# A change to a kernel

A Trainium2 kernel in raw Bass. Each change is traced through the code before it is run; then its result is given, and at the end why.

## The inputs

From the reference program:

~~~python
kernel_name = 'mk_gnn_resnorm_d4_gnn_r8_6271f7'
~~~

The reference program's inputs, by name, type and shape:

~~~text
x: float32 [6250, 64]
src: int32 [200000]
dst: int32 [200000]
edge_attr_16: float32 [200000, 16]
edge_attr_32: float32 [200000, 32]
edge_weight: float32 [200000]
L0_gnn_W_edge: float32 [2, 64, 16]
L0_gnn_b_edge: float32 [2, 64]
L0_gnn_W_pre: float32 [2, 64, 192]
L0_gnn_b_pre: float32 [2, 64]
L0_gnn_W_post: float32 [2, 64, 1024]
L0_gnn_b_post: float32 [2, 64]
L0_gnn_W_lin: float32 [2, 64, 64]
L0_gnn_b_lin: float32 [2, 64]
L0_gnn_bn_gamma: float32 [2, 64]
L0_gnn_bn_beta: float32 [2, 64]
L3_gnn_mW1: float32 [160, 128]
L3_gnn_mb1: float32 [128]
L3_gnn_mW2: float32 [128, 64]
L3_gnn_mb2: float32 [64]
L3_gnn_uW1: float32 [128, 128]
L3_gnn_ub1: float32 [128]
L3_gnn_uW2: float32 [128, 64]
L3_gnn_ub2: float32 [64]
~~~

## The kernel

This version passes the check below. Parts that the changes do not touch are left out, as marked.

~~~python
import numpy as np
import concourse.bass as bass
from concourse import mybir
from contextlib import ExitStack
N, E, F, FE16, FE32, HID = 6250, 200000, 64, 16, 32, 128
P = 128
NB = -(-N // P)
NP = NB * P
TG = 16
GE = TG * P
NI = -(-E // (2 * GE))
NG = 2 * NI
EP = NG * GE
NT = EP // P
SUB = 4
SE = GE // SUB
ST = TG // SUB
D4 = 4
NGR = NP // D4
GB = P // D4
AW = NB * D4
STEPS = 2 * NG * TG
SG = TG
SC = -(-STEPS // P)
SPARE = TG
BLK = GB * AW
BIG = 1.7e38
AVG = float(np.log(17.0))
EPS = 1e-5
CB = 7
NC4 = -(-NB // 4)
KINDS = ["pna", "pna", "mlp"]
NPASS = len(KINDS)
W_OF = {"pna": 4 * F, "mlp": HID}
assert NT + NGR <= STEPS + 1
def before(per_pass):
    out = [0]
# ... lines 38 to 44 stand in the diff
MIDS = {"pna": 4, "mlp": 1}
# ... lines 46 to 56 stand in the diff
SQRTS = [("log",)] + [(n, l, c) for l in (0, 1) for n, m in (("agg", NB // CB), ("bn", 1)) for c in range(m)] \
    + [("ln", 0), ("norm",), ("ln", 1), ("ln", 2), ("ln", 3)]
ORD = {s: n + 1 for n, s in enumerate(SQRTS)}
def build(nc, inp, out):
    f32, bf16, i32 = mybir.dt.float32, mybir.dt.bfloat16, mybir.dt.int32
    ALU, ACT, AX = mybir.AluOpType, mybir.ActivationFunctionType, mybir.AxisListType.X
    ctx = ExitStack()
    with ctx:
        def sb(name, shape, dt=f32):
            return ctx.enter_context(nc.sbuf_tensor(name, shape, dt))
# ... lines 67 to 73 stand in the diff
        same_d = nc.dram_tensor("same_d", (SC * P + 1,), f32).ap()
        dest_d = nc.dram_tensor("dest_d", (SC * P,), i32).ap()
        group_d = nc.dram_tensor("group_d", ((NGR + SPARE) * P, AW), f32).ap()
        scan_d = {k: nc.dram_tensor(f"scan_{k}", (EP, w), f32).ap() for k, w in W_OF.items()}
        scan_store = {k: v.rearrange("(g p t) w -> g p (t w)", p=P, t=TG) for k, v in scan_d.items()}
        arena = sb("arena", [P, NB * 4 * F])
        ident = sb("ident", [P, P])
        lim_buf = sb("lim_buf", [P, 2 * SE])
        ones = sb("ones", [P, P])
        down = lim_buf[:, 0:P]
        corner = lim_buf[:, P:2 * P]
        sgn = sb("sgn", [P, 1])
        nid = sb("nid", [P, NB])
        valid = sb("valid", [P, NB])
        cnt = sb("cnt", [P, NB])
        nz = sb("nz", [P, NB])
# ... lines 90 to 93 left out
        eidx = sb("eidx", [P, NB], i32)
        cur = sb("cur", [P, NB, F])
        acc = sb("acc", [P, NB, F])
        tmp = sb("tmp", [P, NB, F])
        adst = sb("adst", [P, NB, F])
        xt = sb("xt", [F, NP])
# ... lines 100 to 106 stand in the diff
        same = sb("same", [P, 2, SG])
        attr = sb("attr", [FE32, 2, GE])
        gat = sb("gat", [P, 2 * GE])
        mid = sb("mid", [P, 4 * SE])
        dest = sb("dest", [1, 2, SG], i32)
        stage = sb("stage", [P, 2, 4, AW])
# ... lines 113 to 119 stand in the diff
        igrp = ints[0:NB, 288:288 + GB]
        lim = lim_buf[:, :].rearrange("p (r n) -> p r n", r=2)
        qm = mid[:, 0:4 * SE].rearrange("p (r k n) -> p r k n", r=2, k=2)
        proj = [sb(f"proj{l}", [F, 2 * F]) for l in range(2)]
        projb = [sb(f"projb{l}", [1, 2 * F]) for l in range(2)]
# ... lines 125 to 130 left out
        p3 = sb("p3", [F, 2 * HID])
        p3b = sb("p3b", [1, 2 * HID])
        w1c = sb("w1c", [FE32, HID])
        w2 = sb("w2", [HID, F])
        u1a = sb("u1a", [F, HID])
        u1b = sb("u1b", [F, HID])
        ub1 = sb("ub1", [HID, 1])
        u2 = sb("u2", [HID, F])
        ps = ctx.enter_context(nc.psum_tensor("ps", [P, 8, 512], f32))
        rows_out = {k: arena[:, 0:2 * TG * w].rearrange("p (q n) -> p q n", q=2) for k, w in W_OF.items()}
        scan = arena[:, 8192:12288].rearrange("p (k n) -> p k n", k=2)
        ugat = arena[:, 4096:8192].rearrange("p (q t f) -> p q t f", q=2, f=HID)
        gat_m = gat[:, :].rearrange("p (q t f) -> p q t f", q=2, f=HID)
# ... lines 144 to 149 stand in the diff
        ends = {k: arena[:, 0:NB * w].rearrange("p (b w) -> p b w", w=w) for k, w in W_OF.items()}
        agg = gat[:, 0:CB * 5 * F].rearrange("p (b c) -> p b c", c=5 * F)
        aggt = gat[:, CB * 5 * F:CB * 5 * F + 6 * P].rearrange("p (r k n) -> p r k n", r=2, k=3)
        vu = arena[:, 0:NB * 2 * HID].rearrange("p (b w) -> p b w", w=2 * HID)
        used = [0]
        def carve(rows, *free):
            n = int(np.prod(free))
            part = mid[0:rows, used[0]:used[0] + n]
            used[0] += n
            return part.rearrange("p (k n) -> p k n", k=free[0]) if len(free) > 1 else part
        dcur = arena[:, 0:NT].bitcast(i32)
        dprev = arena[:, NT:2 * NT].bitcast(i32)
        keep0 = keep[:, 0, 0:NT]
        lasti = arena[:, 2 * NT:3 * NT].bitcast(i32)
        lastf = arena[:, 3 * NT:4 * NT]
        lcmp = arena[:, 4 * NT:5 * NT]
        drow = arena[:, 0:NP].rearrange("p (b n) -> p b n", n=P).bitcast(i32)
        dcmp = arena[:, NP:2 * NP].rearrange("p (b n) -> p b n", n=P)
        tcount = st1
        tidx = carve(P, NB).bitcast(i32)
        pdst = arena[:, 0:SC * P].rearrange("p (c n) -> p c n", n=P)
        psrc = arena[:, SC * P:2 * SC * P].rearrange("p (c n) -> p c n", n=P)
        pw = arena[:, 2 * SC * P:3 * SC * P].rearrange("p (c n) -> p c n", n=P)
        in_group = tmp[:, 0:NB // 2 * 2, :].rearrange("p (b r) f -> p b (r f)", r=2)
        pblk = gat[:, 0:SC * P].rearrange("p (c n) -> p c n", n=P)
        slotf = arena[:, 0:NGR]
        scmp = arena[:, NGR:2 * NGR]
        slots = arena[:, 2 * NGR:3 * NGR].bitcast(i32)
# ... lines 178 to 215 left out
        ld = [sem(f"group_loaded{q}") for q in range(2)]
        gt = [[sem(f"gathered{q}_{s}") for s in range(SUB)] for q in range(2)]
# ... lines 218 to 229 left out
        same_ok = sem("same_group_made")
        same_st = sem("same_group_stored")
        hot = sem("one_hots_made")
        bld = sem("pair_products")
        acd = sem("pair_rows_added")
# ... lines 235 to 241 stand in the diff
        lnp = sem("block_product")
        ltc = sem("block_product_kept")
        lbt = sem("block_product_turned")
        go_pe = sem("block_turns_begun")
        lnc = sem("block_rows_copied")
        lxr = sem("propagation_input_ready")
        zt = sem("turned")
        md = sem("mid_ready")
        scn = sem("scanned")
# ... lines 251 to 255 left out
        staged = sem("indices_staged")
        go = sem("group_gathers_begun")
        go_sp = sem("group_fetches_begun")
# ... lines 259 to 264 left out
        tab = sem("table_stored")
# ... lines 266 to 288 left out
        def reach(eng, s, base, rel):
            if isinstance(rel, int):
                rel = max(rel, 0)
                if base + rel == 0:
                    return
            eng.wait_ge(s, rel + base)
# ... lines 295 to 315 left out
        def _(sp):
            sp.dma_start(dcur, inp["dst_pad"][1:1 + EP].rearrange("(p n) -> p n", p=P)).then_inc(ld_d, 16)
            sp.dma_start(dprev, inp["dst_pad"][0:EP].rearrange("(p n) -> p n", p=P)).then_inc(ld_d, 16)
            sp.dma_start(lasti, inp["dst_last"].partition_broadcast(P)).then_inc(ld_d, 16)
            def w(dst, src):
                wl.append(1)
                sp.dma_start(dst, src).then_inc(ld_w, 16)
# ... lines 323 to 347 left out
            sp.dma_start(keep_d.rearrange("g n -> (g n)").rearrange("(p n) -> p n", p=P), keep0).then_inc(keep_st, 16)
# ... lines 349 to 352 left out
            sp.dma_start(slots[:, :], ends_d.partition_broadcast(P)).then_inc(slot_ld, 16)
# ... lines 354 to 366 left out
            def store_pairs(k, g, s, q):
                n = SUB * g + s
                reach(sp, acd, PR0[k], 4 * (n + 1))
                sp.sem_inc(go_sp, 1)
                for m in range(4):
                    v = sp.value_load(dest[0:1, q, 4 * s + m:4 * s + m + 1], min_val=0, max_val=(NGR + SPARE - 1) * P)
                    sp.dma_start(group_d[bass.ds(v, P), :], stage[:, s % 2, m, :]).then_inc(ast[s % 2], 16)
            for k, kind in enumerate(KINDS):
                if k == 2:
# ... lines 376 to 385 stand in the diff
                                         group_d[0:NGR * P, :].rearrange("(n g p) w -> n p g w", g=GB, p=P)[
                                             b, :, :, :]).then_inc(ablk_ld[(r + j) % 2], 16)
                        blocks(sp, load_block)
# ... lines 389 to 401 stand in the diff
                        if kind == "pna":
                            sp.dma_start(attr[0:FE16, q, :], inp["a16_g"][g, :, :]).then_inc(ld[q], 16)
                            at = bass.ds(PR0[k] + g * SG, SG)
                            sp.dma_start(step_in[:, q, :, :], step_d[:, :, at]).then_inc(ld[q], 16)
                            sp.dma_start(same[:, q, :], same_d[at].partition_broadcast(P)).then_inc(ld[q], 16)
                            sp.dma_start(dest[:, q, :], dest_d[at].rearrange("(a n) -> a n", a=1)).then_inc(ld[q], 16)
# ... lines 408 to 416 stand in the diff
                if k == 1:
                    sp.wait_ge(bns, 3)
                    sp.dma_start(adst[:, :, :], inp["x"].rearrange("(b p) f -> p b f", p=P)).then_inc(xin, 16)
            sp.wait_ge(fin, 1)
            full = N // P
            sp.dma_start(out[0:full * P, :].rearrange("(b p) f -> p b f", p=P), acc[:, 0:full, :]).then_inc(outs, 16)
            sp.dma_start(out[full * P:N, :], acc[0:N - full * P, full, :]).then_inc(outs, 16)
            sp.wait_ge(outs, 32)
        @block.gpsimd
        def _(pool):
            pool.memset(ident[:, :], 0.0).then_inc(made, 1)
            pool.memset(ones[:, :], 1.0).then_inc(made, 1)
            pool.memset(lim_buf[:, 0:2 * P], 0.0).then_inc(made, 1)
# ... lines 430 to 435 left out
            pool.affine_select(out=ident[:, :], in_=ident[:, :], compare_op=ALU.not_equal, fill=1.0,
# ... lines 437 to 442 left out
            for b in range(NB):
                pool.indirect_dma_start(drow[:, b, :], None, inp["dst_tiles"],
                                        bass.IndirectOffsetOnAxis(ap=tidx[:, b:b + 1], axis=0)).then_inc(drow_ok, 16)
            pool.wait_ge(pair_ok, 1)
            for c in range(SC):
                for dst, src in ((pdst.bitcast(i32), "dst_tiles"), (psrc.bitcast(i32), "src_tiles"), (pw, "w_tiles")):
                    pool.indirect_dma_start(dst[:, c, :], None, inp[src], bass.IndirectOffsetOnAxis(
# ... lines 450 to 478 stand in the diff
                for b in range(NB):
                    pool.indirect_dma_start(ends[kind][:, b, :], None, scan_d[kind], bass.IndirectOffsetOnAxis(
                        ap=eidx[:, b:b + 1], axis=0)).then_inc(er, 16)
        @block.vector
        def _(dve):
            chain = [0]
            def link(ins):
                chain[0] += 1
                ins.then_inc(dch, 1)
                dve.wait_ge(dch, chain[0])
            dve.wait_ge(ld_d, 48)
            dve.tensor_tensor(keep0, dcur, dprev, ALU.is_equal).then_inc(keep_ok, 1)
# ... lines 491 to 497 left out
            link(dve.memset(p3b[:, 0:HID], 0.0))
            dve.wait_ge(made, 11)
            link(dve.tensor_copy(nid[:, :], inid))
            dve.tensor_copy(sid[:, :], isid)
            dve.tensor_copy(iota_c[:, :], icol)
            dve.tensor_copy(spare[:, :], isp)
            link(dve.tensor_copy(endg[:, :], igrp))
            link(dve.memset(stage[:, :, :, :], 0.0))
            link(dve.tensor_scalar(valid[:, :], nid[:, :], float(N), None, ALU.is_lt))
# ... lines 507 to 531 left out
            dve.tensor_scalar(st2[:, :], st1[:, :], 1.0, None, ALU.add).then_inc(rq, 1)
# ... lines 533 to 551 left out
            dve.tensor_tensor(gsm[:, :], gs[:, :], ps[:, 5, 0:SC], ALU.is_equal).then_inc(same_in, 1)
# ... lines 553 to 559 left out
            dve.tensor_scalar(desti[:, :], destf[:, :], float(P), None, ALU.mult).then_inc(dest_ok, 1)
# ... lines 561 to 586 left out
            dve.tensor_copy(psrc, psrc.bitcast(i32)).then_inc(pkey_ok, 1)
            def layer_norm(n, src, res):
                link(dve.reduce_sum(st1[:, :], src[:, :, :], AX))
                link(dve.tensor_scalar(st1[:, :], st1[:, :], 1.0 / F, None, ALU.mult))
                link(dve.tensor_tensor(src[:, :, :], src[:, :, :], bcast(st1[:, :], F), ALU.subtract))
                link(dve.tensor_tensor(tmp[:, :, :], src[:, :, :], src[:, :, :], ALU.mult))
                link(dve.reduce_sum(st2[:, :], tmp[:, :, :], AX))
                dve.tensor_scalar(st2[:, :], st2[:, :], 1.0 / F, EPS, ALU.mult, ALU.add).then_inc(rq, 1)
                dve.wait_ge(rs, ORD["ln", n])
                link(dve.reciprocal(st2[:, :], st2[:, :]))
                link(dve.tensor_tensor(res[:, :, :], src[:, :, :], bcast(st2[:, :], F), ALU.mult))
            def projection(k):
                for j in range(PJN[k]):
                    dve.wait_ge(pjp, PJ0[k] + j + 1)
                    if k == 2:
                        n = min(2, NB - 2 * j)
                        dve.tensor_copy(vu[:, 2 * j:2 * j + n, :], ps[:, 4 + j % 4, 0:n * 2 * HID].rearrange(
                            "p (b w) -> p b w", b=n)).then_inc(pjs, 1)
                    else:
                        n = min(4, NB - 4 * j)
                        v = ps[:, 4 + j % 4, 0:n * 2 * F].rearrange("p (b w) -> p b w", b=n)
                        dve.tensor_copy(tmp[:, 4 * j:4 * j + n, :], v[:, :, 0:F])
                        dve.tensor_copy(adst[:, 4 * j:4 * j + n, :], v[:, :, F:2 * F]).then_inc(pjs, 1)
                dve.wait_ge(pjs, PJ0[k] + PJN[k])
                dve.memset(st2[:, 0:1], 0.0).then_inc(tbr, 1)
            def one_hots(q, s):
                cols = step_in[:, q, :, 4 * s:4 * s + 4]
                dve.tensor_tensor(hot_l[:, s % 2, :, :], iota_c[:, 0:P].unsqueeze(1).broadcast_to([P, 4, P]),
                                  bcast(cols[:, 1, :], P), ALU.is_equal).then_inc(hot, 1)
# ... lines 616 to 621 stand in the diff
                        g = 2 * i + q
# ... lines 623 to 631 stand in the diff
                            reach(dve, scn, SC0[k], SCANS[kind] * n)
                            here = slice(s * SE, (s + 1) * SE)
                            last = (s * SE - 1) % GE
                            dve.tensor_tensor_scan(scan[:, 0, here], keep[:, q, here], data,
                                                   scan[:, 0, last:last + 1], ALU.mult, ALU.add).then_inc(scn, 1)
                            if kind == "pna":
                                dve.tensor_tensor_scan(scan[:, 1, here], lim[:, s % 2, :], qm[:, s % 2, 1, :],
                                                       scan[:, 1, last:last + 1], ALU.min, ALU.max).then_inc(scn, 1)
                                reach(dve, bld, ONE0[k], n + 1)
                                reach(dve, ast[s % 2], 128 * NG * k, 64 * (2 * g + s // 2))
                                for m in range(4):
                                    reach(dve, acd, PR0[k], 4 * n + m)
                                    last_row = stage[:, s % 2, m - 1, :] if m else stage[:, 1 - s % 2, 3, :]
                                    dve.scalar_tensor_tensor(
                                        out=stage[:, s % 2, m, :], in0=last_row,
                                        scalar=same[:, q, 4 * s + m:4 * s + m + 1],
                                        in1=ps[:, 2 + m // 2, (m % 2) * AW:(m % 2 + 1) * AW],
                                        op0=ALU.mult, op1=ALU.add).then_inc(acd, 1)
                turns(dve, body)
                dve.wait_ge(er, ER0[k + 1])
            def pna_nodes(l):
                e = ends["pna"]
                for c in range(NB // CB):
                    bs = slice(c * CB, (c + 1) * CB)
                    reach(dve, atp, NB * l, c * CB)
                    mean, mn, mx, std, ssum = (agg[:, :, f * F:(f + 1) * F] for f in range(5))
                    rd, z = bcast(rden[:, bs], F), bcast(nz[:, bs], F)
# ... lines 659 to 664 left out
                    dve.tensor_scalar(std, std, 0.0, EPS, ALU.max, ALU.add).then_inc(rq, 1)
# ... lines 666 to 671 left out
                    dve.tensor_tensor(ssum, mean, bcast(cnt[:, bs], F), ALU.mult).then_inc(agr, 1)
                    for b in range(c * CB, (c + 1) * CB):
# ... lines 674 to 678 left out
                        dve.scalar_tensor_tensor(out=acc[:, b, :], in0=o[:, 2 * F:3 * F], scalar=att[:, b:b + 1],
                                                 in1=acc[:, b, :], op0=ALU.mult, op1=ALU.add).then_inc(oms, 1)
                dve.wait_ge(oms, NB * (l + 1))
                v = valid[:, NB - 1:NB]
                dve.tensor_scalar(acc[:, NB - 1, :], acc[:, NB - 1, :], v, None, ALU.mult).then_inc(bns, 1)
                dve.wait_ge(bnp, 2 * l + 1)
                fold = ps[:, 0, 0:7 * F].rearrange("p (b f) -> p f b", f=F)
                link(dve.reduce_sum(mu[:, :], fold, AX))
                link(dve.tensor_scalar(mu[:, :], mu[:, :], 1.0 / N, None, ALU.mult))
                mub = mu[:, :].unsqueeze(1).broadcast_to([P, NB, F])
                link(dve.tensor_tensor(acc[:, :, :], acc[:, :, :], mub, ALU.subtract))
                link(dve.tensor_scalar(acc[:, NB - 1, :], acc[:, NB - 1, :], v, None, ALU.mult))
                dve.tensor_tensor(tmp[:, :, :], acc[:, :, :], acc[:, :, :], ALU.mult).then_inc(bns, 1)
                dve.wait_ge(bnp, 2 * l + 2)
                link(dve.reduce_sum(sd[:, :], fold, AX))
                dve.tensor_scalar(sd[:, :], sd[:, :], 1.0 / N, EPS, ALU.mult, ALU.add).then_inc(rq, 1)
                dve.wait_ge(rs, ORD["bn", l, 0])
                link(dve.reciprocal(sd[:, :], sd[:, :]))
                link(dve.tensor_tensor(sd[:, :], sd[:, :], gam[l][:, :], ALU.mult))
                sdb = sd[:, :].unsqueeze(1).broadcast_to([P, NB, F])
                bb = bet[l][:, :].unsqueeze(1).broadcast_to([P, NB, F])
                link(dve.tensor_tensor(acc[:, :, :], acc[:, :, :], sdb, ALU.mult))
                link(dve.tensor_tensor(acc[:, :, :], acc[:, :, :], bb, ALU.add))
                if l == 0:
                    dve.tensor_scalar(cur[:, :, :], acc[:, :, :], 0.0, None, ALU.max).then_inc(xr, 1)
                else:
                    link(dve.tensor_scalar(acc[:, :, :], acc[:, :, :], 0.0, None, ALU.max))
                    dve.wait_ge(xin, 16)
                    link(dve.tensor_tensor(acc[:, :, :], acc[:, :, :], adst[:, :, :], ALU.add))
                    layer_norm(0, acc, cur)
                    dve.memset(first_rows[:, :, F], 1.0).then_inc(lxr, 1)
                    dve.tensor_copy(first_rows[:, :, 0:F], cur[:, :, :]).then_inc(lxr, 1)
            dve.wait_ge(ld_w, 16 * len(wl))
            link(dve.memset(scan[:, :, GE - 1:GE], 0.0))
# ... lines 713 to 719 stand in the diff
            link(dve.reciprocal(norm[:, :], st2[:, :]))
            link(dve.tensor_tensor(acc[:, :, :], acc[:, :, :], cur[:, :, :], ALU.add))
            layer_norm(1, acc, cur)
            nb = bcast(norm[:, :], F)
            link(dve.tensor_copy(adst[:, :, :], cur[:, :, :]))
            dve.tensor_tensor(acc[:, :, :], cur[:, :, :], nb, ALU.mult).then_inc(lxr, 1)
            for j in (3, 4):
                dve.wait_ge(lnc, (j + 1) * NB)
                link(dve.tensor_tensor(tmp[:, :, :], tmp[:, :, :], nb, ALU.mult))
                link(dve.tensor_tensor(adst[:, :, :], adst[:, :, :], tmp[:, :, :], ALU.add))
                if j == 3:
                    dve.tensor_tensor(acc[:, :, :], tmp[:, :, :], nb, ALU.mult).then_inc(lxr, 1)
            link(dve.tensor_scalar(adst[:, :, :], adst[:, :, :], 1.0 / 3.0, None, ALU.mult))
            link(dve.tensor_tensor(adst[:, :, :], adst[:, :, :], cur[:, :, :], ALU.add))
            layer_norm(2, adst, cur)
# ... lines 735 to 740 stand in the diff
            link(dve.tensor_tensor(em, em, bcast(nz[:, :], HID), ALU.mult))
            dve.memset(st1[:, 0:1], 0.0).then_inc(agr, 1)
            for j, b, n in chunks(NB, 4):
                dve.wait_ge(m_a, j + 1)
                b2b = b2[:, :].unsqueeze(1).broadcast_to([P, n, F])
                link(dve.tensor_tensor(acc[:, b:b + n, :], b2b, bcast(cnt[:, b:b + n], F), ALU.mult))
                dve.tensor_tensor(acc[:, b:b + n, :], acc[:, b:b + n, :],
                                  ps[:, 1, 0:n * F].rearrange("p (b f) -> p b f", b=n), ALU.add).then_inc(m_as, 1)
                dve.wait_ge(m_o, j + 1)
                u2b = ub2[:, :].unsqueeze(1).broadcast_to([P, n, F])
                link(dve.tensor_tensor(acc[:, b:b + n, :], ps[:, 4, 0:n * F].rearrange("p (b f) -> p b f", b=n), u2b,
                                       ALU.add))
                dve.tensor_tensor(acc[:, b:b + n, :], acc[:, b:b + n, :], cur[:, b:b + n, :], ALU.add).then_inc(m_os, 1)
# ... lines 754 to 757 left out
        def _(act):
# ... lines 759 to 765 left out
            def evacuate(k, kind, g, s, q):
                w = W_OF[kind]
                n = SUB * g + s
# ... lines 769 to 772 left out
                if kind == "pna":
                    src = ps[:, 4 + 2 * (s % 2):6 + 2 * (s % 2), :].rearrange("p a n -> p (a n)")
                else:
                    src = ps[:, 4 + s, :]
                act.activation(o, src, ACT.Copy).then_inc(ev, 1)
                if s == SUB - 1:
                    reach(act, ev, ONE0[k], n + 1)
                    act.dma_start(scan_store[kind][g, :, :], rows_out[kind][:, q, 0:TG * w]).then_inc(st[q], 16)
# ... lines 781 to 845 left out
            for j, b, n in chunks(NB, 4):
                act.wait_ge(m_e, j + 1)
                act.activation(mid[:, 0:n * P], ps[:, 0, 0:n * P], ACT.Copy).then_inc(m_et, 1)
                act.wait_ge(m_t, j + 1)
                act.activation(mid[0:F, 512:512 + n * P], ps[0:F, 2, 0:n * P], ACT.Copy).then_inc(m_ts, 1)
                act.wait_ge(m_h, j + 1)
                act.activation(mid[:, 1024:1024 + n * P], ps[:, 3, 0:n * P], ACT.Relu, bias=ub1[:, 0:1]).then_inc(m_hs, 1)
            root(("ln", 3), st2[:, :])
        @block.tensor
        def _(pe):
            mm = pe.matmul
# ... lines 857 to 861 left out
            pe.transpose(ps[0:NB, 4, 0:P], ub[:, :], ident[:, :]).then_inc(ubp_ok, 1)
            pe.wait_ge(pair_ok, 1)
            mm(ps[:, 5, 0:SC], down, gs[:, :], start=True, stop=False)
            mm(ps[:, 5, 1:SC], corner, gs[:, 0:SC - 1], start=False, stop=True).then_inc(sh_ok, 1)
            pe.wait_ge(same_in, 1)
            pe.transpose(ps[0:SC, 6, P:2 * P], gs[:, :], ident[:, :])
            pe.transpose(ps[0:SC, 6, 0:P], gsm[:, :], ident[:, :]).then_inc(same_t, 1)
            for l in range(2):
# ... lines 870 to 875 left out
                for r in range(3):
                    for c in range(3):
# ... lines 878 to 880 left out
                        last = mm(o, wo[l][:, k0:k0 + m], wlt[l][:, :], start=True, stop=True)
                last.then_inc(wps, 1)
            pe.wait_ge(wcp, 2)
            pe.wait_ge(pkey_ok, 1)
            for c in range(SC):
                reach(pe, pair_s, 0, c - 3)
                for n, v in enumerate((pdst, psrc, pw)):
                    last = pe.transpose(ps[:, c % 4, n * P:(n + 1) * P], v[:, c, :], ident[:, :])
                last.then_inc(pair_t, 1)
            pe.wait_ge(pair_s, SC)
            def project(k):
                for j, b, n in chunks(NB, 4):
                    if j >= 4:
                        pe.wait_ge(xts, XT0[k] + j - 3)
                    for c in range(n):
                        last = pe.transpose(ps[0:F, j % 4, c * P:(c + 1) * P], cur[:, b + c, :], ident[:, :])
                    last.then_inc(xtp, 1)
                w, bias, m, per = (p3, p3b, 2 * HID, 2) if k == 2 else (proj[k], projb[k], 2 * F, 4)
                for j, b, n in chunks(NB, per):
# ... lines 900 to 902 left out
                    for c in range(n):
                        o = ps[:, 4 + j % 4, c * m:(c + 1) * m]
                        mm(o, xt[:, (b + c) * P:(b + c + 1) * P], w[:, :], start=True, stop=False)
                        last = mm(o, ones[0:1, :], bias[:, :], start=False, stop=True)
                    last.then_inc(pjp, 1)
            def pair_rows(k, g, s, q):
                if KINDS[k] != "pna":
                    return
                n = SUB * g + s
                reach(pe, hot, 5 * ONE0[k], 5 * (n + 1))
                reach(pe, acd, PR0[k], 4 * n)
                for m in range(4):
                    last = mm(ps[:, 2 + m // 2, (m % 2) * AW:(m % 2 + 1) * AW], hot_l[:, s % 2, m, :],
                              hot_r[:, s % 2, m, :], start=True, stop=True)
                last.then_inc(bld, 1)
            def turn_back(k, kind, g, s, q):
                n = SUB * g + s
                reach(pe, scn, SC0[k], SCANS[kind] * (n + 1))
                reach(pe, ev, ONE0[k], n - (1 if kind == "pna" else 3))
                w = W_OF[kind]
                for t in range(ST):
                    c0 = s * SE + t * P
                    if kind == "pna":
                        o = ps[:, 4 + 2 * (s % 2) + t // 2, (t % 2) * 256:(t % 2) * 256 + 256]
                        pe.transpose(o[:, 0:P], scan[:, 0, c0:c0 + P], ident[:, :])
                        last = pe.transpose(o[:, P:2 * P], scan[:, 1, c0:c0 + P], ident[:, :])
                    else:
                        last = pe.transpose(ps[:, 4 + s, t * w:(t + 1) * w], scan[0:w, 0, c0:c0 + P], ident[0:w, 0:w])
                last.then_inc(bt, 1)
            def edges(k, kind):
# ... lines 933 to 954 stand in the diff
                            behind(i, q, s, 2, lambda *at: turn_back(k, kind, *at))
                turns(pe, body)
                pair_rows(k, NG - 1, SUB - 1, 1)
                for s in (SUB - 2, SUB - 1):
                    turn_back(k, kind, NG - 1, s, 1)
            for l in range(2):
# ... lines 961 to 963 left out
                edges(l, "pna")
                for b in range(NB):
# ... lines 966 to 969 left out
                    for c in range(3):
                        m = P if c < 2 else F
                        last = pe.transpose(ps[0:m, b % 2, c * P:(c + 1) * P], agg[:, b % CB, c * P:c * P + m],
                                            ident[:, :])
                    last.then_inc(atp, 1)
# ... lines 975 to 977 left out
                    mm(o, xt[:, b * P:(b + 1) * P], wx[l][:, :], start=True, stop=False)
                    mm(o, ones[0:1, :], wxb[l][:, :], start=False, stop=False)
                    for c in range(3):
                        m = P if c < 2 else F
                        last = mm(o, aggt[0:m, b % 2, c, :], wpost[l][0:m, c, :], start=False, stop=(c == 2))
                    last.then_inc(omp, 1)
                for v in range(2):
                    pe.wait_ge(bns, 2 * l + v + 1)
                    src = acc if v == 0 else tmp
                    for j in range(7):
                        last = mm(ps[:, 0, 0:7 * F], ones[:, :],
                                  src[:, 7 * j:7 * j + 7, :].rearrange("p b f -> p (b f)"), start=(j == 0), stop=(j == 6))
# ... lines 990 to 995 stand in the diff
                    pe.wait_ge(lxr, max(2, j))
                else:
                    pe.wait_ge(lnc, NB * j)
                def turn(b, r):
                    reach(pe, ltc, NB * j, b + 1)
                    reach(pe, lnc, NB * j, b - 1)
                    pe.sem_inc(go_pe, 1)
                    pe.transpose(ps[:, 2 + r, 0:m], outt[0:m, r, :], ident[0:m, 0:m]).then_inc(lbt, 1)
                def product(b, c, r):
# ... lines 1005 to 1007 left out
                    for sh in range(NB):
                        last = mm(ps[0:m, r, 0:P], rows[:, sh, :], ablk[:, slot, :, sh],
                                  start=(sh == 0), stop=(sh == NB - 1))
                    last.then_inc(lnp, 1)
# ... lines 1012 to 1019 left out
            edges(2, "mlp")
            pe.wait_ge(agr, 2 * (NB // CB) + 1)
            for j, b, n in chunks(NB, 4):
                reach(pe, m_et, 0, j)
                for c in range(n):
                    last = pe.transpose(ps[:, 0, c * P:(c + 1) * P], ends["mlp"][:, b + c, :], ident[:, :])
                last.then_inc(m_e, 1)
                pe.wait_ge(m_et, j + 1)
                reach(pe, m_as, 0, j)
                for c in range(n):
                    last = mm(ps[:, 1, c * F:(c + 1) * F], mid[:, c * P:(c + 1) * P], w2[:, :], start=True, stop=True)
                last.then_inc(m_a, 1)
                pe.wait_ge(m_as, j + 1)
                for c in range(n):
                    last = pe.transpose(ps[0:F, 2, c * P:(c + 1) * P], acc[:, b + c, :], ident[:, :])
                last.then_inc(m_t, 1)
                pe.wait_ge(m_ts, j + 1)
                mm(ps[:, 3, 0:n * P], u1b[:, :], mid[0:F, 512:512 + n * P], start=True, stop=False)
                mm(ps[:, 3, 0:n * P], u1a[:, :], xt[:, b * P:(b + n) * P], start=False, stop=True).then_inc(m_h, 1)
                pe.wait_ge(m_hs, j + 1)
                reach(pe, m_os, 0, j)
                for c in range(n):
                    last = mm(ps[:, 4, c * F:(c + 1) * F], mid[:, 1024 + c * P:1024 + (c + 1) * P], u2[:, :],
                              start=True, stop=True)
                last.then_inc(m_o, 1)
def kernel(**inputs):
    import numpy as np
# ... lines 1047 to 1049 left out
    a = {k: np.asarray(v) for k, v in inputs.items()}
    x = np.zeros((NP, F), a["x"].dtype)
    x[:N] = a["x"]
    def padded(v, fill):
        out = np.full((EP,) + v.shape[1:], fill, v.dtype)
# ... lines 1055 to 1066 stand in the diff
        "a16_g": features_first(padded(a["edge_attr_16"], 0)), "a32_g": features_first(padded(a["edge_attr_32"], 0)),
        "wpT": np.ascontiguousarray(a["L0_gnn_W_pre"].transpose(0, 2, 1)),
        "wlT": np.ascontiguousarray(a["L0_gnn_W_lin"].transpose(0, 2, 1)),
        "we": a["L0_gnn_W_edge"], "be": a["L0_gnn_b_edge"], "bp": a["L0_gnn_b_pre"], "bo": a["L0_gnn_b_post"],
        "bl": a["L0_gnn_b_lin"], "wo": a["L0_gnn_W_post"], "gam": a["L0_gnn_bn_gamma"], "bet": a["L0_gnn_bn_beta"],
        "mw1": a["L3_gnn_mW1"], "mb1": a["L3_gnn_mb1"], "mw2": a["L3_gnn_mW2"], "mb2": a["L3_gnn_mb2"],
        "uw1": a["L3_gnn_uW1"], "ub1": a["L3_gnn_ub1"], "uw2": a["L3_gnn_uW2"], "ub2": a["L3_gnn_ub2"],
    }
    nc = bacc.Bacc("TRN2", target_bir_lowering=False, num_devices=1)
    inp = {n: nc.dram_tensor(f"in_{n}", v.shape, mybir.dt.from_np(v.dtype), kind="ExternalInput").ap()
           for n, v in arrays.items()}
    out = nc.dram_tensor("out_0", (N, F), mybir.dt.float32, kind="ExternalOutput").ap()
    build(nc, inp, out)
    r = run(nc, [{f"in_{n}": np.ascontiguousarray(v) for n, v in arrays.items()}], core_ids=[0])
    return r.results[0]["out_0"]
~~~

## The check

Each version is built for the chip and then run in the instruction-level simulator with its race detector on. The run must end, and the outputs must be finite and agree with the reference within bounds. A version can fail by a data race, a semaphore race, a deadlock, NaN or inf, wrong values, a read of memory that it has not written, or a refusal by the build. The simulator fills memory that was never written with NaN and refuses most reads of bytes that still belong to an earlier tile. The race detector takes semaphore waits and drains, with what follows from them, as order. Queue order serves between TensorE's matmuls and transposes, except in the row-tile case below; on another engine it does not order a compute instruction's write after an earlier compute instruction's read, whatever the distance. It also counts as data races, when nothing orders them, two engines on one PSUM bank and 32-partition quadrant, reads included; two matmuls from different row tiles of one tiling mode into one bank and quadrant; and two Pool instructions in which different Q7 cores both read or both write the same 16 partitions, the cores being counted from each operand's start partition. A wait on an engine's compute instruction covers its earlier compute instructions. Most reads of SBUF or PSUM bytes last written under another tensor's name are refused, padding included.

## Change 1, to the kernel above

~~~diff
--- before.py
+++ after.py
@@ -38,7 +38,7 @@
     for kind in KINDS:
         out.append(out[-1] + per_pass[kind])
     return out
-LOADS = {"pna": 5, "mlp": 2}
+LOADS = {"pna": 5, "mlp": 3}
 LD0 = before({k: 16 * NI * v for k, v in LOADS.items()})
 SCANS = {"pna": 2, "mlp": 1}
 SC0 = before({k: NG * SUB * v for k, v in SCANS.items()})
@@ -46,11 +46,12 @@
 MD0 = before({k: NG * SUB * v for k, v in MIDS.items()})
 ONE0 = before({k: NG * SUB for k in SCANS})
 PR0 = before({"pna": NG * SG, "mlp": 0})
-SG0 = before({"pna": NG, "mlp": 2 * NG})
+SG0 = before({"pna": NG, "mlp": NG})
 ST0 = before({k: 16 * NI for k in SCANS})
 ER0 = before({k: 16 * NB for k in SCANS})
-TABLES = {"pna": 1, "mlp": 2}
-GT0 = before({k: 16 * NI * ST * v for k, v in TABLES.items()})
+GT0 = before({k: 16 * NI * ST for k in SCANS})
+TC = -(-NT // P)
+UR = 2 * NP + P
 XT0 = {0: 0, 1: NC4, 2: 2 * NC4}
 PJN = {0: NC4, 1: NC4, 2: -(-NB // 2)}
 PJ0 = {0: 0, 1: NC4, 2: 2 * NC4}
@@ -67,7 +68,9 @@
         def sem(name):
             return ctx.enter_context(nc.semaphore(name))
         vtab = nc.dram_tensor("vtab", (NP, HID), f32).ap()
-        utab = nc.dram_tensor("utab", (NP, HID), f32).ap()
+        utab = nc.dram_tensor("utab", (UR, HID), f32).ap()
+        rank_d = nc.dram_tensor("rank_d", (NG, GE), bf16).ap()
+        base_d = nc.dram_tensor("base_d", (TC * P,), i32).ap()
         keep_d = nc.dram_tensor("keep_d", (NG, GE), bf16).ap()
         ends_d = nc.dram_tensor("ends_d", (NGR,), i32).ap()
         step_d = nc.dram_tensor("step_d", (P, 3, SC * P), f32).ap()
@@ -100,7 +103,6 @@
         st1 = sb("st1", [P, NB])
         st2 = sb("st2", [P, NB])
         idx = sb("idx", [P, 2, TG], i32)
-        idx2 = sb("idx2", [P, 2, TG], i32)
         src_all = sb("src_all", [P, NT], i32)
         keep = sb("keep", [P, 2, GE], bf16)
         step_in = sb("step_in", [P, 2, 3, SG])
@@ -113,7 +115,6 @@
         iota_c = sb("iota_c", [P, AW])
         b2, ub2 = iota_c[:, 0:F], iota_c[:, F:2 * F]
         mu, sd = mid[:, 0:F], mid[:, F:2 * F]
-        dst_all = stage[:, :, :, :].rearrange("p r m n -> p (r m n)").bitcast(i32)
         ints = lim_buf[:, 2 * P:1024].bitcast(i32)
         inid, isid, icol = ints[:, 0:NB], ints[:, NB:NB + SC], ints[:, 80:80 + AW]
         isp = ints[0:SC, 320:320 + P]
@@ -144,6 +145,18 @@
         hots = cur[:, :, :].rearrange("p b f -> p (b f)")[:, 0:8 * (P + AW)].rearrange("p (r n) -> p r n", r=2)
         hot_l = hots[:, :, 0:4 * P].rearrange("p r (m n) -> p r m n", m=4)
         hot_r = hots[:, :, 4 * P:4 * (P + AW)].rearrange("p r (m n) -> p r m n", m=4)
+        tile_keep = keep[:, 0, 0:TC * P].rearrange("p (c n) -> p c n", n=P)
+        rank = keep[:, 1, 0:TC * P].rearrange("p (c n) -> p c n", n=P)
+        begins = mid[:, 256:256 + TC * P // 2].bitcast(bf16).rearrange("p (c n) -> p c n", n=P)
+        inner = mid[:, 1088:1088 + TC * P // 2].bitcast(bf16).rearrange("p (c n) -> p c n", n=P)
+        tri = lim_buf[:, 0:P]
+        begun, begun_sum, begun_run, places = (lim_buf[:, P + 64 * v:P + 64 * v + TC + NB] for v in range(4))
+        placei = lim_buf[:, P + 256:P + 256 + TC + NB].bitcast(i32)
+        first = lim_buf[:, P + 320:P + 320 + TC]
+        empty = lim_buf[:, P + 384:P + 384 + NB]
+        zero = lim_buf[:, 2 * SE - 1:2 * SE]
+        rank_in = tmp[:, :, :].rearrange("p b f -> p (b f)")[:, 0:GE].bitcast(bf16).rearrange("p (q n) -> p q n", q=2)
+        rank_hot = arena[:, 10240:11264].rearrange("p (r n) -> p r n", r=2)
         outt = mid[0:F + 1, 0:2 * P].rearrange("p (r n) -> p r n", r=2)
         ablk = arena[:, :].rearrange("p (r d s) -> p r d s", r=2, s=NB)
         first_rows = gat[:, 0:NB * (F + 1)].rearrange("p (b f) -> p b f", f=F + 1)
@@ -235,7 +248,16 @@
         ast = [sem(f"pair_rows_stored{r}") for r in range(2)]
         samen_ld = sem("next_flags_loaded")
         dest_ok = sem("pair_places_made")
-        dst_ld = sem("destinations_loaded")
+        rk_go = sem("tile_keep_cleared")
+        rk_ld = sem("tile_keep_loaded")
+        rk_in = sem("begun_counted")
+        rk_sum = sem("begun_summed")
+        rk_ok = sem("ranks_made")
+        rk_st = sem("ranks_stored")
+        spread = sem("rows_put_by_rank")
+        bse = [sem(f"bases_loaded{q}") for q in range(2)]
+        win = [[sem(f"window_loaded{q}_{s}") for s in range(SUB)] for q in range(2)]
+        rh = sem("rank_hots_made")
         b2_ld = sem("late_biases_loaded")
         dest_st = sem("pair_places_stored")
         ablk_ld = [sem(f"block_loaded{r}") for r in range(2)]
@@ -376,10 +398,25 @@
                     sp.wait_ge(er, ER0[2])
                     for q in range(2):
                         sp.wait_ge(ast[q], 256 * NG)
-                    sp.dma_start(dst_all, inp["dst_t"]).then_inc(dst_ld, 16)
-                    sp.dma_start(b2, inp["mb2"].partition_broadcast(P)).then_inc(b2_ld, 16)
-                    sp.dma_start(ub2, inp["ub2"].partition_broadcast(P)).then_inc(b2_ld, 16)
+                    sp.wait_ge(rk_go, 1)
+                    flat = keep_d.rearrange("g n -> (g n)")
+                    full = NT // P
+                    sp.dma_start(tile_keep[:, 0:full, :], flat[0:full * P * P].rearrange(
+                        "(c p n) -> p c n", p=P, n=P)).then_inc(rk_ld, 16)
+                    sp.dma_start(tile_keep[0:NT % P, full, :], flat[full * P * P:EP].rearrange(
+                        "(p n) -> p n", n=P)).then_inc(rk_ld, 16)
                     for j in range(5):
+                        if j == 2:
+                            sp.wait_ge(rk_ok, 1)
+                            flat = rank_d.rearrange("g n -> (g n)")
+                            sp.dma_start(flat[0:full * P * P].rearrange("(c p n) -> p c n", p=P, n=P),
+                                         rank[:, 0:full, :]).then_inc(rk_st, 16)
+                            sp.dma_start(flat[full * P * P:EP].rearrange("(p n) -> p n", n=P),
+                                         rank[0:NT % P, full, :]).then_inc(rk_st, 16)
+                            sp.dma_start(base_d.rearrange("(c p) -> p c", p=P), placei[:, 0:TC],
+                                         allow_slow_non_contiguous=True).then_inc(rk_st, 16)
+                            sp.dma_start(b2, inp["mb2"].partition_broadcast(P)).then_inc(b2_ld, 16)
+                            sp.dma_start(ub2, inp["ub2"].partition_broadcast(P)).then_inc(b2_ld, 16)
                         def load_block(b, c, r):
                             reach(sp, lnp, 0, NB * j + b - 1)
                             sp.dma_start(ablk[:, (r + j) % 2, :, :].rearrange("p (g d) s -> p g (d s)", g=GB),
@@ -389,13 +426,39 @@
                 sp.wait_ge(tbr, k + 1)
                 if kind == "mlp":
                     sp.dma_start(vtab.rearrange("(b p) f -> p b f", p=P), vu[:, :, 0:HID]).then_inc(tab, 16)
-                    sp.dma_start(utab.rearrange("(b p) f -> p b f", p=P), vu[:, :, HID:2 * HID]).then_inc(tab, 16)
+                    sp.dma_start(utab[0:NP, :].rearrange("(b p) f -> p b f", p=P),
+                                 vu[:, :, HID:2 * HID]).then_inc(tab, 16)
+                    sp.dma_start(utab[NP:NP + P, :], vu[:, 0, HID:2 * HID]).then_inc(tab, 16)
+                    sp.wait_ge(rk_st, 48)
+                    sp.dma_start(dest[:, 0, :], base_d[0:SG].rearrange("(a n) -> a n", a=1)).then_inc(bse[0], 16)
+                    sp.wait_ge(spread, 16 * NB)
                 else:
                     for h in range(2):
                         sp.dma_start(vtab[:, h * F:(h + 1) * F].rearrange("(b p) f -> p b f", p=P),
                                      tmp[:, :, :]).then_inc(tab, 16)
+                def windows(i, q):
+                    g = 2 * i + q
+                    at = bass.ds((g + 1) * SG, SG)
+                    sp.dma_start(dest[:, 1 - q, :], base_d[at].rearrange("(a n) -> a n", a=1)).then_inc(bse[1 - q], 16)
+                    sp.wait_ge(bse[q], 16 * (i + 1))
+                    sp.sem_inc(go_sp, 1)
+                    for s in range(SUB):
+                        if s == SUB - 1:
+                            reach(sp, scn, SC0[k], (g - 1) * SUB)
+                            sp.sem_inc(go_sp, 1)
+                            sp.dma_start(keep[:, q, :], keep_d[g, :].partition_broadcast(P)).then_inc(ld[q], 16)
+                            sp.dma_start(rank_in[:, q, :], rank_d[g, :].partition_broadcast(P)).then_inc(ld[q], 16)
+                            sp.dma_start(attr[:, q, :], inp["a32_g"][g, :, :]).then_inc(ld[q], 16)
+                        reach(sp, zt, ONE0[k], SUB * (g - 2) + s + 1)
+                        sp.sem_inc(go_sp, 1)
+                        for t in range(s * ST, (s + 1) * ST):
+                            v = sp.value_load(dest[0:1, q, t:t + 1], min_val=0, max_val=NP)
+                            sp.dma_start(ugat[:, q, t, :], utab[bass.ds(v, P), :]).then_inc(win[q][s], 16)
                 def body(i):
                     for q in range(2):
+                        if kind == "mlp":
+                            windows(i, q)
+                            continue
                         reach(sp, scn, SC0[k], (2 * i + q - 1) * SUB * SCANS[kind])
                         g = 2 * i + q
                         sp.dma_start(keep[:, q, :], keep_d[g, :].partition_broadcast(P)).then_inc(ld[q], 16)
@@ -408,9 +471,9 @@
                             if not (isinstance(i, int) and i == 0 and q == 0):
                                 for s in range(SUB):
                                     store_pairs(k, g - 1, s, 1 - q)
-                        if kind == "mlp":
-                            sp.dma_start(attr[:, q, :], inp["a32_g"][g, :, :]).then_inc(ld[q], 16)
                 turns(sp, body)
+                if kind == "mlp":
+                    sp.wait_ge(bse[0], 16 * (NI + 1))
                 if kind == "pna":
                     for s in range(SUB):
                         store_pairs(k, NG - 1, s, 1)
@@ -450,29 +513,26 @@
                         ap=ts[:, c:c + 1], axis=0)).then_inc(pair_ld, 16)
             need = 0
             for k, kind in enumerate(KINDS):
-                need += 32
+                need += 48 if kind == "mlp" else 32
                 pool.wait_ge(tab, need)
-                if k == 2:
-                    pool.wait_ge(dst_ld, 16)
+                if kind == "mlp":
+                    for b in range(NB):
+                        pool.indirect_dma_start(utab, bass.IndirectOffsetOnAxis(
+                            ap=placei[:, TC + b:TC + b + 1], axis=0), vu[:, b, HID:2 * HID], None).then_inc(spread, 16)
                 def body(i):
                     for q in range(2):
                         g = 2 * i + q
                         for s in range(SUB):
-                            reach(pool, gt[q][s], GT0[k], 16 * ST * TABLES[kind] * i)
+                            reach(pool, gt[q][s], GT0[k], 16 * ST * i)
                         pool.sem_inc(go, 1)
                         pool.tensor_copy(idx[:, q, :], src_all[:, bass.ds(g * TG, TG)]).then_inc(staged, 1)
-                        if kind == "mlp":
-                            pool.tensor_copy(idx2[:, q, :], dst_all[:, bass.ds(g * TG, TG)]).then_inc(staged, 1)
-                        reach(pool, staged, SG0[k], TABLES[kind] * (g + 1))
+                        reach(pool, staged, SG0[k], g + 1)
                         for s in range(SUB):
                             reach(pool, zt, ONE0[k], SUB * (g - 2) + s + 1)
                             pool.sem_inc(go, 1)
                             for t in range(s * ST, (s + 1) * ST):
                                 pool.indirect_dma_start(gat_m[:, q, t, :], None, vtab, bass.IndirectOffsetOnAxis(
                                     ap=idx[:, q, t:t + 1], axis=0)).then_inc(gt[q][s], 16)
-                                if kind == "mlp":
-                                    pool.indirect_dma_start(ugat[:, q, t, :], None, utab, bass.IndirectOffsetOnAxis(
-                                        ap=idx2[:, q, t:t + 1], axis=0)).then_inc(gt[q][s], 16)
                 turns(pool, body)
                 for q in range(2):
                     pool.wait_ge(st[q], ST0[k + 1])
@@ -616,6 +676,37 @@
                 for m in range(4):
                     dve.tensor_scalar(hot_r[:, s % 2, m, :], iota_c[:, :], cols[:, 0, m:m + 1],
                                       cols[:, 2, m:m + 1], ALU.is_equal, ALU.mult).then_inc(hot, 1)
+            def make_ranks():
+                dve.wait_ge(rk_ld, 32)
+                link(dve.tensor_scalar(begins, tile_keep, -1.0, 1.0, ALU.mult, ALU.add))
+                link(dve.tensor_copy(first, begins[:, :, 0]))
+                link(dve.reduce_sum(begun[:, 0:TC], begins, AX))
+                link(dve.tensor_copy(begun[:, TC:TC + NB], nz[:, :]))
+                dve.tensor_scalar(tri, iota_c[:, 0:P], nid[:, 0:1], None, ALU.is_gt).then_inc(rk_in, 1)
+                link(dve.memset(begins[:, :, 0], 0.0))
+                link(dve.memset(inner, 1.0))
+                link(dve.memset(inner[:, :, 0], 0.0))
+                link(dve.memset(zero, 0.0))
+                link(dve.tensor_tensor_scan(rank.rearrange("p c n -> p (c n)"), inner.rearrange("p c n -> p (c n)"),
+                                            begins.rearrange("p c n -> p (c n)"), zero, ALU.mult, ALU.add))
+                dve.wait_ge(rk_sum, 1)
+                link(dve.tensor_copy(begun_sum, ps[:, 7, 64:64 + TC + NB]))
+                for part in (slice(0, TC), slice(TC, TC + NB)):
+                    link(dve.tensor_tensor_scan(begun_run[:, part], ones[:, part], begun_sum[:, part], zero,
+                                                ALU.mult, ALU.add))
+                link(dve.tensor_tensor(places, begun_run, begun_sum, ALU.subtract))
+                link(dve.tensor_tensor(places, places, ps[:, 7, 0:TC + NB], ALU.add))
+                link(dve.tensor_tensor(places[:, 0:TC], places[:, 0:TC], first, ALU.add))
+                link(dve.tensor_scalar(places[:, 0:TC], places[:, 0:TC], -1.0, None, ALU.add))
+                link(dve.tensor_scalar(empty, nid[:, :], float(NP + P), None, ALU.add))
+                link(dve.tensor_tensor(places[:, TC:], places[:, TC:], empty, ALU.subtract))
+                link(dve.tensor_tensor(places[:, TC:], places[:, TC:], nz[:, :], ALU.mult))
+                link(dve.tensor_tensor(places[:, TC:], places[:, TC:], empty, ALU.add))
+                dve.tensor_copy(placei, places).then_inc(rk_ok, 1)
+            def rank_hots(q, s, n):
+                reach(dve, zt, ONE0[2], n - 1)
+                dve.tensor_scalar(rank_hot[:, s % 2, :], rank_in[:, q, s * SE:(s + 1) * SE], nid[:, 0:1], None,
+                                  ALU.is_equal).then_inc(rh, 1)
             def segment_scans(k, kind):
                 def body(i):
                     for q in range(2):
@@ -623,9 +714,11 @@
                         reach(dve, ld[q], LD0[k], 16 * LOADS[kind] * (i + 1))
                         for s in range(SUB):
                             n = SUB * g + s
-                            if kind == "pna":
-                                for ahead in range(0 if s == 0 else s + 1, min(s + 2, SUB)):
+                            for ahead in range(0 if s == 0 else s + 1, min(s + 2, SUB)):
+                                if kind == "pna":
                                     one_hots(q, ahead)
+                                else:
+                                    rank_hots(q, ahead, SUB * g + ahead)
                             reach(dve, md, MD0[k], MIDS[kind] * (n + 1))
                             data = qm[:, s % 2, 0, :]
                             reach(dve, bt, ONE0[k], n - SUB + 1)
@@ -713,7 +806,10 @@
             for l in range(2):
                 projection(l)
                 segment_scans(l, "pna")
+                if l == 1:
+                    dve.memset(keep[:, 0, :], 1.0).then_inc(rk_go, 1)
                 pna_nodes(l)
+            make_ranks()
             dve.wait_ge(lnc, 3 * NB)
             dve.tensor_scalar(st2[:, :], norm[:, :], 1.0, None, ALU.max).then_inc(rq, 1)
             dve.wait_ge(rs, ORD["norm",])
@@ -735,6 +831,7 @@
             link(dve.memset(scan[:, :, GE - 1:GE], 0.0))
             dve.memset(st1[:, 0:1], 0.0).then_inc(xr, 1)
             projection(2)
+            dve.wait_ge(spread, 16 * NB)
             segment_scans(2, "mlp")
             dve.wait_ge(b2_ld, 32)
             em = ends["mlp"]
@@ -933,22 +1030,27 @@
                 def body(i):
                     for q in range(2):
                         g = 2 * i + q
+                        for s in range(SUB):
+                            reach(pe, gt[q][s], GT0[k], 16 * ST * (i + 1))
+                            if kind == "mlp":
+                                pe.wait_ge(win[q][s], 16 * ST * (i + 1))
                         reach(pe, ld[q], LD0[k], 16 * LOADS[kind] * (i + 1))
                         for s in range(SUB):
                             n = SUB * g + s
                             z = ps[:, s % 2, :]
-                            reach(pe, gt[q][s], GT0[k], 16 * ST * TABLES[kind] * (i + 1))
                             reach(pe, md, MD0[k], MIDS[kind] * (n - 1))
                             if kind == "pna":
                                 mm(z, gw[k][:, :], attr[0:FE16, q, s * SE:(s + 1) * SE], start=True, stop=False)
                             if kind == "mlp":
+                                reach(pe, rh, 0, n + 1)
                                 mm(z, w1c[:, :], attr[:, q, s * SE:(s + 1) * SE], start=True, stop=False)
                             for t in range(ST):
                                 tt = s * ST + t
                                 last = mm(z[:, t * P:(t + 1) * P], gat_m[:, q, tt, :], ident[:, :],
                                           start=False, stop=(t == ST - 1 and kind == "pna"))
                                 if kind == "mlp":
-                                    last = mm(z[:, t * P:(t + 1) * P], ugat[:, q, tt, :], ident[:, :],
+                                    last = mm(z[:, t * P:(t + 1) * P], ugat[:, q, tt, :],
+                                              rank_hot[:, s % 2, t * P:(t + 1) * P],
                                               start=False, stop=(t == ST - 1))
                             last.then_inc(zt, 1)
                             behind(i, q, s, 1, lambda *at: pair_rows(k, *at))
@@ -990,6 +1092,10 @@
                     last.then_inc(bnp, 1)
             loaded = [0, 0]
             for j in range(5):
+                if j == 1:
+                    pe.wait_ge(rk_in, 1)
+                    mm(ps[:, 7, 0:TC + NB], tri, begun, start=True, stop=True)
+                    mm(ps[:, 7, 64:64 + TC + NB], ones[:, :], begun, start=True, stop=True).then_inc(rk_sum, 1)
                 rows = [first_rows, acc, tmp, acc, acc][j]
                 m = F + 1 if j == 0 else F
                 if j in (0, 3, 4):
@@ -1055,12 +1161,12 @@
         out[:E] = v
         return out
     src, w = padded(a["src"], 0), padded(a["edge_weight"], 0)
-    dst, dst0 = padded(a["dst"], NP), padded(a["dst"], 0)
+    dst = padded(a["dst"], NP)
     before_first = np.full((1,), -1, dst.dtype)
     def features_first(v):
         return np.ascontiguousarray(v.reshape(NG, GE, v.shape[1]).transpose(0, 2, 1))
     arrays = {
-        "x": x, "src_t": np.ascontiguousarray(src.reshape(NT, P).T), "dst_t": np.ascontiguousarray(dst0.reshape(NT, P).T),
+        "x": x, "src_t": np.ascontiguousarray(src.reshape(NT, P).T),
         "dst_pad": np.concatenate([before_first, dst]), "dst_tiles": dst.reshape(NT, P),
         "src_tiles": src.reshape(NT, P), "w_tiles": w.reshape(NT, P),
         "dst_last": np.ascontiguousarray(dst.reshape(NT, P)[:, P - 1]),
~~~

### Trace

1. The hunks, in order.
 - Counters: `LOADS["mlp"]` 2→3, `SG0` mlp 2·NG→NG, `GT0` loses its table factor; `TC`, `UR` are new.
 - DRAM: `utab` grows to `UR` rows; `rank_d` and `base_d` are new.
 - SBUF: `idx2` and `dst_all` go. New views lie in `keep`, `mid`, `lim_buf`, `tmp` and `arena[10240:11264]`.
 - Semaphores: `dst_ld` goes; `rk_*`, `spread`, `bse`, `win` and `rh` come.
 - SP: tile flags in, ranks and bases out, `b2`/`ub2` later, a third `tab` DMA, `windows`.
 - Pool: scatter of `vu` into `utab`; second gather gone.
 - DVE: `make_ranks`, `rank_hots`, a memset of `keep[:, 0]`, a wait on `spread`.
 - PE: two matmuls in bank 7; `gt`/`win` waits at the group's head; `rank_hot` replaces `ident`.
 - Host: `dst_t` and `dst0` go.

2. Sizes. NB=49, NP=6272, NG=98, NI=49, NT=1568, TC=13, UR=12672, TC+NB=62. `tile_keep` and `rank` use 1664 of 2048 bf16. `begins` is mid 256..1088 and `inner` 1088..1920, of 2048 words. In `lim_buf` (1024 words): `tri` 0..128; four 62-wide views from 128, 192, 256, 320; `placei` 384..446; `first` 448..461; `empty` 512..561; `zero` 1023. Nothing overlaps. SBUF shrinks by 128 bytes per partition.

3. Tile flags. Does anything read stale bytes? `dve.memset(keep[:, 0, :], 1.0).then_inc(rk_go, 1)` follows `dve.wait_ge(er, ER0[k + 1])`, which lies behind all scans of pass 1. SP waits `rk_go`, then loads 12 full columns and 32 partitions of column 12 (196608 + 4096 = 200704 flags). Partitions 32..127 of column 12 stay 1, so `begins` is 0 there. DVE waits `rk_ld` at 32. Closed.

4. Values in `make_ranks`. `begins` is 1−keep; column sums and `nz` enter `begun`. `tri[p,j]` is j>p, so the first matmul gives the count on lower partitions. The second gives column totals, and run minus sum gives the earlier columns. Base of tile t is begins before t, plus `first`, minus 1. Edge 0 has `before_first` −1, hence base 0. The scan with `inner` 0 at n=0 restarts per tile and counts to at most 127, exact in bf16. For nodes the same sum counts non-empty nodes before, which is the segment rank because `keep` marks runs of equal destination. `nz` multiplies `em` at the end, so it is 1 for a node with edges; its making is left out.

5. DVE chain. Every producer before a dependent reader goes through `link`. `tri` carries `rk_in`; the earlier `begun` writes were waited. The memset of `begins[:, :, 0]` follows the linked reads of `first` and `reduce_sum`. `tensor_tensor(places, places, ps[...])` has one PSUM input, which is legal.

6. Bank 7. Does another engine touch it at j=1? Propagation uses banks r and 2+r. The evacuations of pass 1 ended before `er`, and PE waits `rk_in`. Two `start=True` matmuls in one bank clear written bits, not data, as the Trainium skill's PSUM page says, and neither accumulates, so columns 0..61 survive. DVE reads after `rk_sum`; bank 7 is next written by `project(2)`, behind later `xr` work. Closed.

7. Shared buffers during propagation. `outt` is mid 0..256, below `begins`. `iota_c` gets `b2` only after `rk_ok`, past the `tri` read. `lim` is used only under `kind == "pna"`, so `placei` survives to the scatter.

8. Cycle through `rk_ok`? SP blocks at j=2 for it. DVE needs `rk_sum`, which PE issues at the start of j=1 after j=0, whose blocks SP has loaded. DVE needs nothing later. No cycle.

9. Table and scatter. Pool's need is 32+32+48=112, matching three `tab` DMAs. `vu` spans all 12544 words of `arena`, so ugat, rows, scan and `rank_hot` all lie on it. SP waits `spread` 784 before windows; DVE waits it before scans; ACT rows follow the scans. The scatter waits `tab`, so the table reads of `vu` are covered too. `placei` is ordered through `rk_ok`, SP and `tab`.

10. Scatter rows. Non-empty nodes go to distinct ranks; empty ones to NP+128+nid, at most 12671 < 12672. No index repeats, which the Trainium skill's DMA page demands within one DMA. A window reads v..v+127; rows 0..NP+127 were first filled, so a row with zero weight is finite. Padding edges have a rank at most 6250, so v ≤ NP holds. Whether the detector uses actual scatter rows is not shown; actual rows are disjoint.

11. Base loads. Before the loop `bse[0]` gets 16. i=0,q=0: loads `dest[:,1]`, waits `bse[0]`≥16. q=1: loads `dest[:,0]`, waits `bse[1]`≥16. i=1: waits 32. Last, g=97 loads base_d[1568:1584], inside 1664, and SP waits 16·50. Each wait precedes the next increment of that semaphore, so none of these waits is a semaphore race. Does the load of `dest[:, 1-q]` race with the `value_load`s of the previous group? Each value has to be in a register on the issuing sequencer before the window DMA that uses it can be issued, and the dest DMA is issued after that. The Trainium skill does not state this case exactly; a small doubt remains.

12. Window slots. `ugat[:, q, t]` waits `zt`≥4(g−2)+s+1, PE's last read of the slot. g=0 clamps to the base; g=50, s=1 waits 194, covering sub-block 193. Four DMAs give 64 per `win[q][s]`, and PE waits 64(i+1). keep, rank_in and attr wait `scn`≥4(g−1): group g−2 has been scanned, so its hots and products are complete. Three loads give 48, as `LOADS` says.

13. One-hots. Slot s%2 waits `zt`≥n−1, so n−2 has been consumed. `rank_hots` for sub 0,1 come at s=0, 2 at s=1, 3 at s=2: four per group, and PE waits `rh`≥n+1. Its place, 10240..11264, is `scan[:, 1]`, which mlp never reads; the seed column 12287 lies outside.

14. Deadlock in the pipeline? PE at the head of g waits `ld` for g, hence scans of g−2. The last one, 4g−5, needs `bt`≥4g−8, and PE has turned back through 4g−3. At z(4g+2), `rh` needs scan 4g issued, whose `bt`≥4g−3 is met after turn 4g−1. Turn n−2 needs scan n−2, which needs hots n−1 with `zt`≥n−2. All advance.

15. Product. `ugat` [128 rows,128] against `rank_hot` [128 rows,128 edges] selects row base+rank per edge into z, after `w1c` with `start=True` covered the bank. Pool's `staged` is g+1 with base NG per pass; `gt` is 64 per group. Both match.

16. Weighing. No fault is found. The riskiest new access is window and one-hot writes over `vu`; `sp.wait_ge(spread, 16 * NB)` and the DVE twin close it. Residual doubts are the detector's view of scatter and `dest` reuse, and builder acceptance of the bf16 scan output and size-changing bitcast. The forecast is a pass.

Verdict before the run: it passes the check (chance of passing: 77 in 100).

### Result

The version passed the check.

## Why change 1 passed

A near version failed with a semaphore race:

~~~text
SemaphoreRace: The program ends on core 0 but no engine of the core is ordered after these semaphore increments. Wait for each on core 0 before the program ends (a plain Pool drain also waits for Pool's own DMAs):
  semaphore $152 bases_loaded0: SP (I-3204) (incremented it to 800)
~~~

From that version to this one:

~~~diff
--- before.py
+++ after.py
@@ -473,4 +473,6 @@
                                     store_pairs(k, g - 1, s, 1 - q)
                 turns(sp, body)
+                if kind == "mlp":
+                    sp.wait_ge(bse[0], 16 * (NI + 1))
                 if kind == "pna":
                     for s in range(SUB):
~~~

The easiest line to lose is the wait after the window loop. `windows` loads one group ahead: each trip does `sp.dma_start(dest[:, 1 - q, :], ...).then_inc(bse[1 - q], 16)` and then `sp.wait_ge(bse[q], 16 * (i + 1))`. `bse[0]` gets 16 before the loop and 16 in each of the 49 trips with q=1, 800 in all. The last wait in the loop, at i=48 and q=0, is for 784. The load at g=97 takes rows 1568 to 1583 of `base_d`, inside its 1664, and no later group uses them, so no data wait covers it. `bse[1]` gets 784 and is waited to 784 at i=48, q=1.

Here `sp.wait_ge(bse[0], 16 * (NI + 1))` waits for 800. The near version lacks only that wait and its `if kind == "mlp":`, and its message names exactly this increment: `bases_loaded0`, "incremented it to 800", with no engine ordered after it before the program ends.

The rule comes from the message: a DMA's semaphore increment must have an engine of the core ordered after it before the program ends.

The trace in hindsight. The forecast was right. Step 11 decided it: it counts the prologue load, the last load at g=97 and "SP waits 16·50", which is 800. It does not say that this wait alone orders the final increment, and step 16 ranks the writes over `vu` as riskier. Steps 6 and 7 rest partly on left-out ACT and Pool lines, and step 4 leaves the making of `nz` open. The pass settles, for the checker, the doubt in step 11 about reusing `dest`, the doubt in step 10 about the scatter rows, and the doubts in step 16 about the bf16 scan output and the bitcast. It settles none of them for the chip.

To carry over. Where a change adds a loop that loads one step ahead, count the increments of each load semaphore against the last wait on it. The surplus load of the final trip needs an engine of the core ordered after its increment before the program ends, for instance by a wait, or by a plain Pool drain if it is one of Pool's own DMAs, even if nothing reads its data.
